# A change to a kernel

A Trainium2 kernel in raw Bass. Each change is traced through the code before it is run; then its result is given, and at the end why.

## The inputs

From the reference program:

~~~python
kernel_name = 'mk_gps_d2_gnn_r32_aa2be9'
~~~

The reference program's inputs, by name, type and shape:

~~~text
x: float32 [3125, 256]
src: int32 [50000]
dst: int32 [50000]
edge_type_8: int32 [50000]
L0_gnn_weight: float32 [8, 256, 256]
L0_gnn_h_bias: float32 [256]
L0_gnn_loop_weight: float32 [256, 256]
L0_mix_t: float32 [4]
L0_mix_w_qkv: float32 [256, 384]
L0_mix_mem_kv: float32 [2, 4, 32, 4]
L0_mix_w_out: float32 [128, 256]
L0_mix_b_out: float32 [256]
L0_mix_g_out: float32 [256]
L0_mix_g_pre: float32 [256]
L0_ffn_Wg: float32 [256, 8]
L0_ffn_bg: float32 [8]
L0_ffn_bias: float32 [8]
L0_ffn_W1: float32 [8, 256, 512]
L0_ffn_b1: float32 [8, 512]
L0_ffn_W2: float32 [8, 512, 256]
L0_ffn_b2: float32 [8, 256]
L1_gnn_comps: float32 [3, 8, 4]
L1_gnn_bases: float32 [3, 4, 256, 256]
L1_gnn_roots: float32 [3, 256, 256]
L1_gnn_biases: float32 [3, 256]
L1_mix_w_qkv: float32 [256, 1536]
L1_mix_w_out: float32 [512, 256]
L1_mix_b_out: float32 [256]
L1_ffn_Wr: float32 [256, 8]
L1_ffn_br: float32 [8]
L1_ffn_ln_g: float32 [8, 256]
L1_ffn_ln_b: float32 [8, 256]
L1_ffn_W1: float32 [8, 256, 1024]
L1_ffn_b1: float32 [8, 1024]
L1_ffn_W2: float32 [8, 1024, 256]
L1_ffn_b2: float32 [8, 256]
~~~

## The kernel

This version passes the check below. Parts that the changes do not touch are left out, as marked.

~~~python
import concourse.bass as bass
from concourse import mybir
from contextlib import ExitStack
F32 = mybir.dt.float32
I32 = mybir.dt.int32
ALU = mybir.AluOpType
ACT = mybir.ActivationFunctionType
X = mybir.AxisListType.X
NODES, D = 3125, 256
P = 125
T = NODES // P
U = 5
TI = T // U
KC = D // 128
R = 8
EDGES = 50000
EC = EDGES // P
GROUP = 256
GROUPS = (EDGES + T * (GROUP - 1)) // GROUP
GS = 4
GROUPS = -(-GROUPS // GS) * GS
GU = 8
GR = GROUPS // GU
CH = GROUP // 128
COLS = GROUPS * CH
OS = 8
OL = 7
PADC = 3 * OS * CH
NE = 8
SLOT = 256
SLOTS = (2 * NODES + NE * (SLOT - 1)) // SLOT
SLOTS += SLOTS % 2
EPS = 1e-5
SCU = 8
HEAD = 8
HEAD_DMA = 16
class Chain:
    def __init__(self, eng, sem):
        self.eng, self.sem, self.n, self.base = eng, sem, 0, 0
    def __call__(self, ins):
        self.step(ins)
        self.wait()
    def step(self, ins):
        ins.then_inc(self.sem, 1)
        self.n += 1
    def wait(self):
        self.eng.wait_ge(self.sem, self.n)
    def loop(self, i, steps):
        self.base = self.n
        self.n = self.base + i * steps
    def end(self, rounds, steps):
        self.n = self.base + rounds * steps
def gps_block(nc, x_in, src, dst, etype, w0, hb0, wl0, t0, wqkv0, memkv, wout0, bout0, gout0, gpre0,
# ... lines 54 to 56 left out
    with ctx:
        def sb(name, shape, dt=F32):
            return ctx.enter_context(nc.sbuf_tensor(name, shape, dt))
        def sem(name):
            return ctx.enter_context(nc.semaphore(name))
        def dram(name, shape, dt=F32):
            return nc.dram_tensor(name, shape, dt, kind="Internal").ap()
# ... lines 64 to 68 left out
        xn = sb("xn", [P, T, D])
# ... lines 70 to 77 left out
        G = sb("G", [128, GS, CH, D])
# ... lines 79 to 94 left out
        SA = [accb[0:P, EC * n:EC * (n + 1)] for n in range(9)]
# ... lines 96 to 139 left out
        va = sm[0:P, 32:32 + T]
# ... lines 141 to 153 left out
        mv = tmpb[0:P, 4096 + 6 * T:4096 + 8 * T].rearrange("p (t n) -> p t n", n=2)
# ... lines 155 to 170 left out
        pb = [ctx.enter_context(nc.psum_tensor(f"pb{i}", [128, 512], F32)) for i in range(8)]
# ... lines 172 to 182 left out
        s_bn = sem("s_bn")
        s_sq = sem("s_sq")
        s_ln = sem("s_ln")
# ... lines 186 to 239 left out
        s_cmbd = sem("s_cmbd")
# ... lines 241 to 251 left out
        def row(ap, n=128):
            return ap.partition_broadcast(n)
# ... lines 254 to 258 left out
        NEV = [0, 0, 0, 0, 0, 0]
# ... lines 260 to 262 left out
        PASSES = {}
        def tile_pass(name, nk, blocks):
            k = len(PASSES)
            inst = dict(k=k, nk=nk, blocks=blocks, ev=[NEV[j] for j in range(len(blocks))],
                        blk=sum(len(q["blocks"]) * T for q in PASSES.values()))
            for j in range(len(blocks)):
                NEV[j] += T
            PASSES[name] = inst
# ... lines 271 to 275 left out
        tile_pass("gnn1", KC, w_hx + w_loop)
        tile_pass("gnn2", KC, w_hx + w_loop)
        tile_pass("gate1", KC, [(wg[:, 1, :, :], "v")])
        HSTN = {"gnn0": 0, "gnn1": 1, "gnn2": 2}
        def xT_copy(copy, name, s):
            nk = PASSES[name]["nk"]
            copy(xT[:, s, 0:nk, :], pb[6 + s % 2][:, 0:nk * P].rearrange("p (k n) -> p k n", n=P)).then_inc(s_xT, 1)
        def xT_free(eng, name, i, s):
            q = PASSES[name]
            eng.wait_ge(s_trn, HEAD + q["k"] * T + i * U + s + 1)
            eng.wait_ge(s_blk, HEAD + q["blk"] + len(q["blocks"]) * U * i)
        def pass_act(act, name, source, evac=None, func=ACT.Copy, ready=None):
            q = PASSES[name]
            k0, nk, nb = q["k"] * T, q["nk"], len(q["blocks"])
            with act.Fori(0, TI) as i:
                act.wait_ge(s_trn, HEAD + k0 + i * U)
                if ready:
# ... lines 293 to 295 left out
                for s in range(U):
# ... lines 297 to 300 left out
                    for j, (_, e) in enumerate(q["blocks"]):
                        if e == "a":
                            act.wait_ge(s_blk, HEAD + q["blk"] + nb * t + j + 1)
                            evac(act, i, s, j)
        def pass_pe(pe, name, weights=None):
            q = PASSES[name]
            k0, nk, nb = q["k"] * T, q["nk"], len(q["blocks"])
            def transposes(i, s):
                t = i * U + s
                pe.wait_ge(s_stg, k0 + t + 1)
                if s >= 2:
                    pe.wait_ge(s_xT, HEAD + k0 + t - 1)
                else:
                    pe.wait_ge(s_xT, HEAD + k0 + i * U)
                for k in range(nk):
                    last = nc.tensor.transpose(pb[6 + s % 2][:, P * k:P * (k + 1)],
                                               stage[:, s, 128 * k:128 * (k + 1)], ident[0:P, 0:P])
                last.then_inc(s_trn, 1)
            with pe.Fori(0, TI) as i:
                transposes(i, 0)
                for s in range(U):
                    if s + 1 < U:
                        transposes(i, s + 1)
                    t = i * U + s
                    pe.wait_ge(s_xT, HEAD + k0 + t + 1)
                    for j, (w, _) in enumerate(q["blocks"]):
                        if weights is not None and s == 0 and j < 4:
                            pe.wait_ge(s_cmb, weights + j + 1)
                        pe.wait_ge(s_eva[j], HEAD + q["ev"][j] + t)
                        n = w.shape[2]
                        for k in range(nk):
                            last = nc.tensor.matmul(pb[j][0:P, 0:n], xT[:, s, k, :], w[:, k, :],
                                                    start=(k == 0), stop=(k == nk - 1))
                        last.then_inc(s_blk, 1)
        def pass_dve(dve, name, evac):
            q = PASSES[name]
            nb = len(q["blocks"])
            def blocks(i, s):
                for j, (_, e) in enumerate(q["blocks"]):
                    if e == "v":
                        dve.wait_ge(s_blk, HEAD + q["blk"] + nb * (i * U + s) + j + 1)
                        evac(dve, i, s, j)
            with dve.Fori(0, TI) as i:
                for s in range(U):
                    if nb > 1:
                        blocks(i, s)
                        continue
                    xT_free(dve, name, i, s)
                    xT_copy(nc.vector.tensor_copy, name, s)
                    if s:
                        blocks(i, s - 1)
                if nb == 1:
                    blocks(i, U - 1)
        def hx_free(eng, name, i, s):
            n = HSTN[name]
            per = (3, 2)[s % 2]
            eng.wait_ge(s_hst[s % 2], HEAD_DMA + 16 * (n * per * TI + per * i + s // 2))
        def hx_copy(eng, name, copy):
            def evac(e, i, s, j):
                hx_free(e, name, i, s)
                copy(hst[:, s % 2, 2 * j:2 * j + 2, :], pb[j][0:P, :].rearrange("p (a d) -> p a d", d=D))\
                    .then_inc(s_eva[j], 1)
            return evac
        def hx_store(sp, name):
            q = PASSES[name]
            with sp.Fori(0, TI) as i:
                for s in range(U):
                    for j in range(4):
                        sp.wait_ge(s_eva[j], HEAD + q["ev"][j] + i * U + s + 1)
                        sp.sem_inc(s_turn_sp, 1)
                    sp.dma_start(hx_v[bass.ds(i * U + s, 1), :, :, :].rearrange("a p r d -> (a p) r d"),
                                 hst[:, s % 2, :, :]).then_inc(s_hst[s % 2], 16)
        def hx_done(eng, name):
            n = HSTN[name] + 1
            for z, per in enumerate((3, 2)):
                eng.wait_ge(s_hst[z], HEAD_DMA + 16 * n * per * TI)
        H = [f0_w1.shape[2], f1_w1.shape[2]]
        MW = [(f0_w1, f0_b1, f0_w2, f0_b2, None, None), (f1_w1, f1_b1, f1_w2, f1_b2, f1_g, f1_b)]
        wreg = [tmpb, accb]
        NLOAD = [2, 4]
        gnnb = [accb[:, 4096:6144], tmpb[:, 0:2048]]
        def gnn_weights_sp(sp, n):
            for k in range(KC):
                sp.dma_start(gnnb[n][:, 1024 * k:1024 * (k + 1)].rearrange("p (b n) -> p b n", b=4),
                             bases[n].rearrange("b (k p) n -> k p b n", p=128)[k]).then_inc(s_w1l, 16)
                sp.dma_start(wcat[:, k, R * D:], roots[n].rearrange("(k p) n -> k p n", p=128)[k]).then_inc(s_w1l, 16)
        def mw1(n, z):
            return wreg[z][:, 0:2 * H[n]].rearrange("p (k h) -> p k h", k=KC)
        def mw2(n, z):
            return wreg[z][:, 2048:2048 + 2 * H[n]].rearrange("p (j d) -> p j d", d=D)
        def moe_sp(sp, n):
            w1, b1, w2, b2, g, b = MW[n]
            HC = H[n] // 128
            sp.wait_ge(s_rt, 2 * n + 2)
            def store(i, z):
                sp.wait_ge(s_mo[z], HEAD + n * SLOTS // 2 + i + 1)
                sp.dma_start(ys_d.rearrange("(m a p) d -> m p a d", p=128, a=2)[bass.ds(2 * i + z, 1)]
                             .rearrange("m p a d -> (m p) a d"), ysb[z]).then_inc(s_ys[z], 16)
            def load_rows(i, z):
                sp.dma_start(xsr[z], xs_d.rearrange("(m a p) d -> m p a d", p=128, a=2)[bass.ds(2 * i + z, 1)]
                             .rearrange("m p a d -> (m p) a d")).then_inc(s_ml[z], 16)
            def load_first(i, z, rows=True):
                e = sp.value_load(eidr[0:1, n, bass.ds(2 * i + z, 1)], min_val=0, max_val=NE - 1)
                sp.dma_start(mw1(n, z), w1[bass.ds(e, 1)].rearrange("a (k p) h -> (a p) k h", p=128)).then_inc(s_mw1[z], 16)
                if rows:
                    load_rows(i, z)
                sp.dma_start(par[0:HC, z, :], b1[bass.ds(e, 1)].rearrange("a (j p) -> (a j) p", p=128)).then_inc(s_ml[z], 16)
                if g is not None:
                    for m, v in enumerate((g, b)):
                        sp.dma_start(par[HC + 2 * m:HC + 2 * m + 2, z, :],
                                     v[bass.ds(e, 1)].rearrange("a (j p) -> (a j) p", p=128)).then_inc(s_ml[z], 16)
            def load_second(i, z):
                e = sp.value_load(eidr[0:1, n, bass.ds(2 * i + z, 1)], min_val=0, max_val=NE - 1)
                sp.dma_start(mw2(n, z), w2[bass.ds(e, 1)].rearrange("a (j p) d -> (a p) j d", p=128)).then_inc(s_mw2[z], 16)
                sp.dma_start(b2c[:, z, :], b2[bass.ds(e, 1)].rearrange("a d -> (a d)").partition_broadcast(128))\
                    .then_inc(s_mw2[z], 16)
            for z in range(2):
                load_first(0, z, rows=False)
                load_second(0, z)
            for s in range(U):
                sp.wait_ge(s_dst[s], 32 * TI * (n + 1))
            for z in range(2):
                load_rows(0, z)
            with sp.Fori(0, SLOTS // 2 - 1) as i:
                for z in range(2):
                    sp.wait_ge(s_mh, HEAD + (0, SLOTS * (H[0] // 128))[n] + HC * (2 * i + z + 1))
                    load_first(i + 1, z)
                    store(i, z)
                    load_second(i + 1, z)
            for z in range(2):
                store(SLOTS // 2 - 1, z)
        def bins(engine, first):
            return nc.values_load_multi_w_load_instructions(binr[0:1, bass.ds(first, GU)], [engine],
                                                            min_val=0, max_val=T - 1,
                                                            skip_runtime_bounds_check_because="a count of the T - 1 "
                                                            "tiles after the first")[1]
        def groups(eng, body, first=0):
            with eng.Fori(first, GR) as i:
                for u in range(GU):
                    body(i, u)
            for u in range(GROUPS % GU):
                body(GR, u)
        def groups_beside(eng, n, body, beside):
            for u in range(GU):
                body(0, u)
                beside(0, u, True, False)
            with eng.Fori(1, T) as i:
                for u in range(GU):
                    body(i, u)
                    beside(i, u, True, n == 1)
            if n == 1:
                for u in range(GU):
                    beside(T, u, False, True)
            groups(eng, body, T)
        def gather_pool(pool, n):
# ... lines 456 to 469 left out
            groups(pool, rows)
        def rounds(eng, body):
            body(0, 0, True)
            with eng.Fori(0, (TI - 1) // 2) as i:
                body(2 * i + 1, 1, False)
                body(2 * i + 2, 0, False)
        def dispatch_pool(pool, n):
            g = nc.gpsimd
            pool.wait_ge(s_rt, 2 * n + 1)
            def body(i, z, first):
                for m in range(2):
                    g.tensor_copy(mix[:, z, m, :], pwi[:, m, bass.ds(i * U, U)]).then_inc(s_dix, 1)
                pool.wait_ge(s_dix, 2 * (n * TI + i) + 2)
                for s in range(U):
                    pool.wait_ge(s_dsp, n * T + i * U + s + 1)
                    if not first:
                        pool.sem_inc(s_turn, 1)
                        pool.wait_ge(s_dst[s], 32 * (n * TI + i))
                        pool.sem_inc(s_turn, 1)
                    for m in range(2):
                        g.indirect_dma_start(xs_d, bass.IndirectOffsetOnAxis(mix[:, z, m, s:s + 1], axis=0),
                                             stage[:, s, :], None).then_inc(s_dst[s], 16)
            rounds(pool, body)
        def combine_pool(pool, n):
            g = nc.gpsimd
            for z in range(2):
                pool.wait_ge(s_ys[z], HEAD_DMA + 16 * SLOTS // 2 * (n + 1))
            def body(i, z, first):
                for m in range(2):
                    g.tensor_copy(mix[:, z, m, :], pwi[:, m, bass.ds(i * U, U)]).then_inc(s_cix, 1)
                pool.wait_ge(s_cix, 2 * (n * TI + i) + 2)
                for s in range(U):
                    if not first:
                        pool.wait_ge(s_cmbd, HEAD + n * T + (i - 1) * U + s + 1)
                        pool.sem_inc(s_turn, 1)
                    for m in range(2):
                        g.indirect_dma_start(yg[:, s, m, :], None, ys_d,
                                             bass.IndirectOffsetOnAxis(mix[:, z, m, s:s + 1], axis=0))\
                            .then_inc(s_cg[s], 16)
            rounds(pool, body)
        def prefix_pe(pe, n, operand):
            pe.wait_ge(s_v2p, operand)
            nc.tensor.matmul(pb[7][0:P, 0:n], tri[0:P, 0:P], tot[:, 0:n], start=True, stop=True)
            nc.tensor.matmul(pb[6][0:P, 0:n], ones[0:P, 0:P], tot[:, 0:n], start=True, stop=True).then_inc(s_q, 1)
        def gather_pe(pe, n):
            banks = 4 if n == 0 else 2
            def invert_t(g, q):
                if not isinstance(g, int) or g > 0:
                    pe.wait_ge(s_oC, g)
                for c in range(CH):
                    last = nc.tensor.transpose(pb[2][0:P, 128 * c:128 * (c + 1)], ohs[q][:, c, :], ident[:, :])
                last.then_inc(s_oT, 1)
            tiles = []
            def invert_m(g, z, b, first=False):
                if not first:
                    pe.wait_ge(s_iv, g)
                for c in range(CH):
                    last = nc.tensor.matmul(pb[3][:, R * c:R * (c + 1)], ohT[:, z, c, :],
                                            cnt[:, bass.ds(b, 1), :].rearrange("p a r -> p (a r)"), start=True, stop=True)
                last.then_inc(s_iP, 1)
# ... lines 530 to 563 left out
            def beside(i, u, now, late):
                k = (n - 1) * T + i
                if now and u == 1:
                    pe.wait_ge(s_kst, k + 1)
                    for c in range(KC):
                        last = nc.tensor.transpose(pb[7][:, P * c:P * (c + 1)], stage[:, 0, 128 * c:128 * (c + 1)],
                                                   ident[0:P, 0:P])
                    last.then_inc(s_ktr, 1)
                if late and u in (3, 4):
                    pe.wait_ge(s_kkk, HEAD + i)
                    pe.wait_ge(s_kev, HEAD + i)
                    for h in (2 * (u - 3), 2 * (u - 3) + 1):
                        last = nc.tensor.matmul(pb[6][:, 128 * h:128 * (h + 1)], vt[:, 128 * h:128 * (h + 1)],
                                                kt[:, 128 * h:128 * (h + 1)], start=False, stop=False,
                                                skip_group_check=True)
                    if u == 4:
                        last.then_inc(s_dt, 1)
                if now and n == 1 and u in (3, 4, 5, 6):
                    if u == 3:
                        pe.wait_ge(s_kxT, k + 1)
                    pe.wait_ge((s_kkk, s_kev)[(u - 3) // 2], HEAD + i)
                    c, kv = (u - 3) % 2, (u - 3) // 2
                    last = nc.tensor.matmul(pb[4 + kv][0:P, :], xT[:, 0, c, :], wkv[:, c, 512 * kv:512 * (kv + 1)],
                                            start=(c == 0), stop=(c == KC - 1))
                    if c == KC - 1:
                        last.then_inc(s_kmm, 1)
                if now and n == 2 and u == 3:
                    pe.wait_ge(s_kxT, k + 1)
                    pe.wait_ge(s_kev, HEAD + k)
                    for c in range(KC):
                        last = nc.tensor.matmul(pb[3][0:P, 0:D], xT[:, 0, c, :], P1v[:, c, :],
                                                start=(c == 0), stop=(c == KC - 1))
                    last.then_inc(s_kmm, 1)
            groups_beside(pe, n, sums, beside)
        def moe_pe(pe, n):
            HC = H[n] // 128
            NL = 16 * NLOAD[n]
# ... lines 601 to 603 left out
            def transposes(i, z):
                pe.wait_ge(s_ml[z], b0 + NL * (i + 1))
                pe.wait_ge(s_mx, HEAD + n * SLOTS + 2 * i + z)
                for k in range(KC):
                    for a in range(2):
                        nc.tensor.transpose(pb[7][:, 256 * k + 128 * a:256 * k + 128 * (a + 1)],
                                            xsr[z][:, a, 128 * k:128 * (k + 1)], ident[:, :])
                nc.tensor.transpose(pb[6][:, 0:np_], par[0:np_, z, :], ident[0:np_, 0:np_]).then_inc(s_mt, 1)
            def tile(i, z, ahead):
                pe.wait_ge(s_mx, HEAD + n * SLOTS + 2 * i + z + 1)
                pe.wait_ge(s_mw1[z], 16 * (n * SLOTS // 2 + i + 1))
                for j in range(HC):
                    h0 = hb + HC * (2 * i + z) + j
                    pe.wait_ge(s_ma, HEAD + (h0 - 3 if j >= 4 else h0 - j))
                    for k in range(KC):
                        last = nc.tensor.matmul(pb[j % 4][:, 0:SLOT], mw1(n, z)[:, k, 128 * j:128 * (j + 1)],
# ... lines 620 to 639 left out
        def moe_act(act, n):
            HC = H[n] // 128
# ... lines 642 to 645 left out
            act.wait_ge(s_rt, 2 * n + 1)
            def body(i, z, first):
                for s in range(U):
                    if not first:
                        act.wait_ge(s_dst[s], 32 * (n * TI + i))
                    ac.activation(stage[:, s, :], xn[:, bass.ds(i * U + s, 1), :].rearrange("p a d -> p (a d)"),
                                  ACT.Copy).then_inc(s_dsp, 1)
            rounds(act, body)
            with act.Fori(0, SLOTS // 2) as i:
                for z in range(2):
                    for j in range(HC):
# ... lines 657 to 659 left out
                        ac.activation(hT[:, j, :], pb[j % 4][:, 0:SLOT], (ACT.Relu, ACT.Gelu)[n],
                                      bias=parT[:, z, j:j + 1]).then_inc(s_ma, 1)
        def NEVQ(name, j=0):
            return PASSES[name]["ev"][j] + T
# ... lines 664 to 677 left out
        def prefix(dve, ch, n, size, shift, q):
            v = nc.vector
            dve.sem_inc(s_v2p, 1)
            dve.wait_ge(s_q, q)
            ch(v.tensor_scalar(tti[:, 0:n], pb[6][0:P, 0:n], float(size - 1), None, ALU.add))
            ch(v.tensor_scalar(tti[:, 0:n], tti[:, 0:n], shift, None, ALU.arith_shift_right))
            ch(v.tensor_copy(tt[:, 0:n], tti[:, 0:n]))
            ch(v.tensor_tensor_scan(bs[:, 0:n], ones[0:P, 0:n], tt[:, 0:n], 0.0, ALU.mult, ALU.add))
            ch(v.tensor_tensor(bs[:, 0:n], bs[:, 0:n], tt[:, 0:n], ALU.subtract))
            ch(v.scalar_tensor_tensor(off[:, 0:n], bs[:, 0:n], float(size), pb[7][0:P, 0:n], ALU.mult, ALU.add))
# ... lines 688 to 703 left out
            def stage_round(to, array, i, count):
                v.tensor_copy(to[:, :], array[:, bass.ds(i * GU * CH, GU * CH)]).then_inc(s_col, 1)
                dve.wait_ge(s_col, count)
            def invert(g, q):
                dve.wait_ge(s_iP, HEAD + g + 1)
                for c in range(CH):
                    k = q * CH + c
                    last = v.scalar_tensor_tensor(tq[:, c, :], iota[:, 0:R], typs[:, k:k + 1], pb[3][:, R * c:R * (c + 1)],
                                                  ALU.is_equal, ALU.mult, accum_out=invs[:, k:k + 1])
                last.then_inc(s_iv, 1)
            def keep(i):
                v.tensor_copy(inv[:, bass.ds(i * GU * CH, GU * CH)], invs[:, :])
# ... lines 716 to 753 left out
            def beside(i, u, now, late):
                k = (n - 1) * T + i
                if now and n == 2 and u == 4:
                    dve.wait_ge(s_kmm, HEAD + 2 * T + i + 1)
                    xt = x[:, bass.ds(i, 1), :].rearrange("p a d -> p (a d)")
                    v.tensor_tensor(xt, pb[3][0:P, 0:D], xt, ALU.add).then_inc(s_kev, 1)
                if late and u == 0:
                    dve.wait_ge(s_sqk, 2 * i)
                    v.tensor_reduce(var[:, 8:16], sqv[:, 512:1024].rearrange("p (h d) -> p h d", d=64), X, ALU.add)\
                        .then_inc(s_kss, 1)
                    dve.wait_ge(s_kss, HEAD + 3 * i - 1)
                    v.tensor_scalar(var, var, 1.0 / 64, EPS, ALU.mult, ALU.add).then_inc(s_kss, 1)
                if late and u == 1:
                    dve.wait_ge(s_krt, i)
                    v.reciprocal(var, var).then_inc(s_krc, 1)
                    dve.wait_ge(s_krc, 2 * i - 1)
                    v.tensor_tensor(rkv, var[:, 0:8], var[:, 8:16], ALU.mult).then_inc(s_krc, 1)
                    dve.wait_ge(s_krc, 2 * i)
                    dve.wait_ge(s_dt, HEAD + i - 1)
                    v.tensor_tensor(kt.rearrange("p (h d) -> p h d", d=64),
                                    pb[4][0:P, :].rearrange("p (h d) -> p h d", d=64),
                                    rkv.unsqueeze(2).to_broadcast([P, 8, 64]), ALU.mult).then_inc(s_kkk, 1)
                if now and n == 1 and u == 6:
                    dve.wait_ge(s_sqk, 2 * i + 1)
                    v.tensor_reduce(var[:, 0:8], sqv[:, 0:512].rearrange("p (h d) -> p h d", d=64), X, ALU.add)\
                        .then_inc(s_kss, 1)
# ... lines 780 to 783 left out
        def gather_act(act, n):
            ac = nc.scalar
            def ahead(g, u):
                act.wait_ge(s_oT, g + 6)
                last = ac.activation(ohT[:, (u + 1) % 2, :, :], pb[2][0:P, 0:CH * 128].rearrange("p (c e) -> p c e", e=128),
                                     ACT.Copy)
                if not isinstance(g, int) or -2 <= g < GROUPS - 2:
                    q = (u + 2) % OS
                    for c in range(CH):
                        last = ac.activation(ohs[q][:, c, :], ohs[q][:, c, :], ACT.Copy,
                                             scale=invs[:, q * CH + c:q * CH + c + 1])
                last.then_inc(s_oC, 1)
            def beside(i, u, now, late):
                k = (n - 1) * T + i
                if late and u == 0:
                    act.wait_ge(s_kmm, HEAD + 2 * i)
                    act.wait_ge(s_dt, HEAD + i - 1)
                    ac.activation(vt, pb[5][0:P, :], ACT.Copy).then_inc(s_kev, 1)
                if now and u == 0:
                    act.wait_ge(s_ktr, HEAD + k)
                    ac.activation(stage[:, 0, :], xn[:, bass.ds(i, 1), :].rearrange("p a d -> p (a d)"), ACT.Copy)\
                        .then_inc(s_kst, 1)
                if late and u == 1:
                    act.wait_ge(s_kss, HEAD + 3 * i)
                    ac.activation(var, var, ACT.Sqrt).then_inc(s_krt, 1)
                if now and u == 2:
                    act.wait_ge(s_ktr, HEAD + k + 1)
                    act.wait_ge(s_kmm, HEAD + (2 * i if n == 1 else 2 * T + i))
                    ac.activation(xT[:, 0, :, :], pb[7][:, 0:KC * P].rearrange("p (k n) -> p k n", n=P), ACT.Copy)\
                        .then_inc(s_kxT, 1)
                if now and n == 1 and u in (5, 7):
                    kv = (u - 5) // 2
                    act.wait_ge(s_kmm, HEAD + 2 * i + kv + 1)
                    act.wait_ge(s_kss, HEAD + 3 * i)
                    ac.activation(sqv[:, 512 * kv:512 * (kv + 1)], pb[4 + kv][0:P, :], ACT.Square).then_inc(s_sqk, 1)
            if n == 1:
                for g in range(-5, 0):
                    ahead(g, g)
                groups_beside(act, n, lambda i, u: ahead(i * GU + u, u), beside)
            else:
                with act.Fori(0, T) as i:
                    for u in range(GU):
                        beside(i, u, True, False)
        def statistics(dve, i):
            for s in range(U):
                t = i * U + s
                last = nc.vector.bn_stats(bst[:, bass.ds(t, 1), :].rearrange("p a n -> p (a n)"),
                                          x[:, bass.ds(t, 1), :].rearrange("p a d -> p (a d)"))
            last.then_inc(s_bn, 1)
        def moe_dve(dve, ch, n):
            v = nc.vector
            name = ("gate0", "gate1")[n]
            HC = H[n] // 128
            gb = gatb[:, 3, :]
            if n == 0:
                ch(v.tensor_tensor(gb, gatb[:, 0, :], gatb[:, 1, :], ALU.add))
            else:
                ch(v.tensor_copy(gb, gatb[:, 2, :]))
            def evac(e, i, s, j):
                v.tensor_tensor(lg[:, bass.ds(i * U + s, 1), :].rearrange("p a e -> p (a e)"), pb[0][0:P, 0:NE], gb,
                                ALU.add).then_inc(s_eva[0], 1)
            pass_dve(dve, name, evac)
            dve.wait_ge(s_eva[0], HEAD + NEVQ(name))
            lj = lg[:, :, :].unsqueeze(2).to_broadcast([P, T, NE, NE])
            le = lg[:, :, :].unsqueeze(3).to_broadcast([P, T, NE, NE])
            ch.step(v.tensor_tensor(big, lj, le, ALU.is_gt))
            ch(v.tensor_tensor(big2, lj, le, ALU.is_equal))
            ch(v.tensor_tensor(big2, big2, ltm[:, :, :].unsqueeze(1).to_broadcast([P, T, NE, NE]), ALU.mult))
            ch(v.tensor_tensor(big, big, big2, ALU.add))
            ch(v.tensor_reduce(rk[:, :, :], big, X, ALU.add))
            for m in range(2):
                ch(v.tensor_scalar(sel[:, m], rk[:, :, :], float(m), None, ALU.is_equal))
            ch(v.tensor_tensor(sel[:, 2], sel[:, 0], sel[:, 1], ALU.add))
            for m in range(2):
                ch(v.tensor_tensor(rk[:, :, :], sel[:, m], lg[:, :, :], ALU.mult))
                ch(v.tensor_reduce(pw[:, m, :], rk[:, :, :], X, ALU.add))
            v.tensor_tensor(pw[:, 1, :], pw[:, 1, :], pw[:, 0, :], ALU.subtract).then_inc(s_v2a, 1)
            dve.wait_ge(s_a2v, 3 + n)
            ch(v.tensor_scalar(pw[:, 0, :], pw[:, 1, :], 1.0, None, ALU.add))
            ch(v.reciprocal(pw[:, 0, :], pw[:, 0, :]))
# ... lines 864 to 884 left out
            def operands(i, z):
                t = n * SLOTS + 2 * i + z
                dve.wait_ge(s_mt, t + 1)
                np_ = HC + (4 if n else 0)
                v.tensor_copy(parT[:, z, 0:np_], pb[6][:, 0:np_]).then_inc(s_mp, 1)
                dve.wait_ge(s_mp, t + 1)
# ... lines 891 to 898 left out
            def outputs(i, z):
                dve.wait_ge(s_my[z], HEAD + n * SLOTS // 2 + i + 1)
                dve.wait_ge(s_ys[z], HEAD_DMA + 16 * (n * SLOTS // 2 + i))
                v.tensor_tensor(ysb[z], pb[4 + z][:, :].rearrange("p (a d) -> p a d", d=D),
                                b2c[:, z, :].unsqueeze(1).to_broadcast([128, 2, D]), ALU.add).then_inc(s_mo[z], 1)
# ... lines 904 to 912 left out
            with dve.Fori(0, TI) as i:
                for s in range(U):
                    t = i * U + s
                    dve.wait_ge(s_cg[s], 32 * (n * TI + i + 1))
                    xt = x[:, bass.ds(t, 1), :].rearrange("p a d -> p (a d)")
                    v.scalar_tensor_tensor(xt, yg[:, s, 0, :], pw[:, 0, bass.ds(t, 1)], xt, ALU.mult, ALU.add)\
                        .then_inc(s_cm1, 1)
                    dve.wait_ge(s_cm1, n * T + t + 1)
                    v.scalar_tensor_tensor(xt, yg[:, s, 1, :], pw[:, 1, bass.ds(t, 1)], xt, ALU.mult, ALU.add)\
                        .then_inc(s_cmbd, 1)
                if n == 0:
                    dve.wait_ge(s_cmbd, HEAD + (i + 1) * U)
                    dve.sem_inc(s_turn_dve, 1)
                    statistics(dve, i)
            dve.wait_ge(s_cmbd, HEAD + (n + 1) * T)
        block = ctx.enter_context(nc.Block())
        @block.sync
        def _(sp):
# ... lines 931 to 943 left out
                sp.dma_start(wg[:, 1, k, :], f1_wr.rearrange("(k p) n -> k p n", p=128)[k]).then_inc(s_par, 16)
            sp.dma_start(gpre[:, :], gpre0.rearrange("(k p) -> p k", p=128), allow_slow_non_contiguous=True).then_inc(s_par, 16)
            for h in range(4):
                sp.dma_start(memk[:, 32 * h:32 * h + 32], memkv[0, h].rearrange("d m -> m d"), allow_slow_non_contiguous=True).then_inc(s_par, 16)
                sp.dma_start(memv[:, 32 * h:32 * h + 32], memkv[1, h].rearrange("d m -> m d"), allow_slow_non_contiguous=True).then_inc(s_par, 16)
            sp.dma_start(wo0[:, :], wout0).then_inc(s_par, 16)
            for n, a in enumerate((hb0, bout0, gout0, biases[0], biases[1], bout1)):
                sp.dma_start(bc[:, n, :], row(a)).then_inc(s_par, 16)
            for n in range(2):
                sp.dma_start(compb[:, n, :], row(comps[n].rearrange("r b -> (r b)"))).then_inc(s_par, 16)
            for n, a in enumerate((f0_bg, f0_bias, f1_br)):
                sp.dma_start(gatb[:, n, :], row(a, P)).then_inc(s_par, 16)
            for n in range(SLOTS // 4):
                sp.dma_start(xs_z[n], zeros).then_inc(s_zd, 16)
            hx_store(sp, "gnn0")
            for z in range(2):
                sp.wait_ge(s_sct[z], 16 * SCU * (EC // (2 * SCU)))
            sp.dma_start(recs[:, :, :], rec_v).then_inc(s_recl, 16)
            sp.wait_ge(s_ln, 2 * T)
            gnn_weights_sp(sp, 0)
            moe_sp(sp, 0)
            sp.wait_ge(s_ln, 3 * T)
            for k in range(KC):
                sp.dma_start(wq1[:, k, :], wqkv1.rearrange("(k p) n -> k p n", p=128)[k][:, 0:512]).then_inc(s_wm, 16)
            sp.dma_start(wo1, wout1.rearrange("(j p) n -> p j n", p=128)).then_inc(s_wm, 16)
            hx_store(sp, "gnn1")
            sp.wait_ge(s_blk, HEAD + PASSES["gnn2"]["blk"])
            for k in range(KC):
                sp.dma_start(wkv[:, k, :], wqkv1.rearrange("(k p) n -> k p n", p=128)[k][:, 512:1536]).then_inc(s_wm, 16)
            sp.wait_ge(s_v2p, 9)
            gnn_weights_sp(sp, 1)
            hx_store(sp, "gnn2")
            moe_sp(sp, 1)
            for n in range(TI):
                sp.wait_ge(s_cmbd, HEAD + T + U * (n + 1))
                sp.dma_start(out_v[:, U * n:U * (n + 1), :], x[:, U * n:U * (n + 1), :]).then_inc(s_out, 16)
            sp.wait_ge(s_out, 16 * TI)
        @block.gpsimd
        def _(pool):
            ch = Chain(pool, s_pool)
# ... lines 984 to 1019 left out
            def scatter(i, first):
                for z in range(2):
                    c = i * 2 * SCU + z * SCU
                    if not first:
                        pool.wait_ge(s_sct[z], 16 * SCU * i)
                    g.tensor_copy(scix[:, z, :], posi[:, bass.ds(c, SCU)]).then_inc(s_cst, 1)
                    g.tensor_copy(scrc[:, z, :, :], rec[:, bass.ds(c, SCU), :]).then_inc(s_cst, 1)
                    pool.wait_ge(s_cst, 4 * i + 2 * z + 2)
                    pool.sem_inc(s_turn, 1)
                    for m in range(SCU):
                        g.indirect_dma_start(rec_d, bass.IndirectOffsetOnAxis(scix[:, z, m:m + 1], axis=0),
                                             scrc[:, z, m, :], None).then_inc(s_sct[z], 16)
# ... lines 1032 to 1050 left out
            def done(ins):
                ins.then_inc(s_q, 1)
# ... lines 1053 to 1105 left out
        def _(act):
            ac = nc.scalar
            def square(src_, dst_):
                ac.activation(dst_, src_, ACT.Square).then_inc(s_sq, 1)
            for m in (s_xT, s_eva[1], s_eva[3], s_ma, s_kev):
                act.sem_inc(m, HEAD)
            RA = [0]
            def root(o, count=None):
                act.wait_ge(s_rsv, (RA[0] if count is None else count) + 1)
                ac.activation(o, o, ACT.Sqrt).then_inc(s_rsa, 1)
                if count is None:
                    RA[0] += 1
            def normed(n):
                return lambda i: act.wait_ge(s_ln, n * T + (i + 1) * U)
            def tsrc(a):
                return lambda t: a[:, bass.ds(t, 1), :].rearrange("p a d -> p (a d)")
            root(va)
            act.wait_ge(s_ln, T)
            square(xn[:, :, :], tmp)
            root(r0)
# ... lines 1126 to 1141 left out
            pass_act(act, "gnn1", tsrc(xn), hx_copy(act, "gnn1", lambda o, i: ac.activation(o, i, ACT.Copy)),
                     ready=normed(2))
            hx_done(act, "gnn1")
            act.wait_ge(s_v2p, 9)
            gather_act(act, 1)
# ... lines 1147 to 1149 left out
            gather_act(act, 2)
            root(va)
            pass_act(act, "gate1", tsrc(xn), ready=normed(3))
            moe_act(act, 1)
        @block.vector
        def _(dve):
            ch = Chain(dve, s_vec)
            v = nc.vector
            AX = X
            def bt(a, n):
                return a.unsqueeze(2).to_broadcast([a.shape[0], a.shape[1], n])
            def btm(a, n):
                return a.unsqueeze(1).to_broadcast([a.shape[0], n, a.shape[1]])
            RS = [0]
            def rsq(o, scale, eps, lo=None, mul=1.0, count=None):
                k = RS[0] if count is None else count
                if lo is None:
                    v.tensor_scalar(o, o, scale, eps, ALU.mult, ALU.add).then_inc(s_rsv, 1)
                else:
                    v.tensor_scalar(o, o, lo, None, ALU.max).then_inc(s_rsv, 1)
                dve.wait_ge(s_rsa, k + 1)
                ch(v.reciprocal(o, o))
                if mul != 1.0:
                    ch(v.tensor_scalar(o, o, mul, None, ALU.mult))
                if count is None:
                    RS[0] += 1
            def ln(n, counted=False):
                if not counted:
                    with dve.Fori(0, TI) as i:
                        statistics(dve, i)
                dve.wait_ge(s_bn, (TI + 1) * n + TI)
                for t in range(T):
                    last = v.bn_aggr(mv[:, t, :], bst[:, t, :])
                last.then_inc(s_bn, 1)
                dve.wait_ge(s_bn, (TI + 1) * (n + 1))
                ch(v.tensor_copy(va, mv[:, :, 1]))
                rsq(va, 1.0, EPS)
                with dve.Fori(0, TI) as i:
                    for s in range(U):
                        t = i * U + s
                        v.tensor_scalar(xn[:, bass.ds(t, 1), :].rearrange("p a d -> p (a d)"),
                                        x[:, bass.ds(t, 1), :].rearrange("p a d -> p (a d)"),
                                        mv[:, bass.ds(t, 1), 0:1].rearrange("p a c -> p (a c)"), va[:, bass.ds(t, 1)],
                                        ALU.subtract, ALU.mult).then_inc(s_ln, 1)
                dve.wait_ge(s_ln, T * (n + 1))
            for m in [s_eva[0], s_eva[2], s_eva[4], s_eva[5], s_acc, s_mx, s_cmbd, s_kss, s_kkk] + s_mo:
                dve.sem_inc(m, HEAD)
            dve.wait_ge(s_edge, 48)
            dve.wait_ge(s_const, 2)
            dst_f, typ_f, bin_f, posf, t1, t2, gof = SA[3], SA[4], SA[5], SA[6], SA[7], SA[8], SA[1]
            ch.step(v.tensor_copy(dst_f, SA[1].bitcast(I32)))
            ch.step(v.tensor_copy(typ_f, SA[2].bitcast(I32)))
            ch(v.tensor_copy(t2, SA[0].bitcast(I32)))
            ch(v.tensor_scalar(t1.bitcast(I32), dst_f, 4195.0, None, ALU.mult))
            ch(v.tensor_scalar(t1.bitcast(I32), t1.bitcast(I32), 19, None, ALU.arith_shift_right))
            ch(v.tensor_copy(bin_f, t1.bitcast(I32)))
            ch.step(v.scalar_tensor_tensor(rec[:, :, 0], typ_f, float(NODES), t2, ALU.mult, ALU.add))
            ch.step(v.scalar_tensor_tensor(rec[:, :, 1].bitcast(F32), bin_f, -float(P), dst_f, ALU.mult, ALU.add))
            ch.step(v.tensor_copy(rec[:, :, 2].bitcast(F32), typ_f))
            ch.step(v.tensor_copy(rec[:, :, 3].bitcast(F32), typ_f))
            one_c = t2
            ch.wait()
            ch(v.memset(one_c, 1.0))
            S0, S1 = SA[0], SA[1]
            spare = [SA[0], SA[1], SA[2], SA[7], SA[6]]
            with dve.Fori(0, TI) as i:
                ch.loop(i, U)
                for s in range(U):
# ... lines 1218 to 1220 left out
                    ch.step(v.tensor_scalar(spare[s], bin_f, iota[0:P, bass.ds(b, 1)], 0.0, ALU.is_equal, ALU.add,
                                            accum_out=tot[:, bass.ds(b, 1)]))
            ch.end(TI, U)
            ch.wait()
            prefix(dve, ch, T, GROUP, 8, 1)
            masks, counts = [SA[2].bitcast(I32), SA[7].bitcast(I32)], [SA[1], SA[0]]
            with dve.Fori(0, TI) as i:
                ch.loop(i, 3 * U)
                done = ch.n
                def mask(s, need):
                    if need is not None:
                        dve.wait_ge(s_vec, done + need)
                    ch.step(v.tensor_scalar(masks[s % 2], bin_f, iota[0:P, bass.ds(i * U + s, 1)], None, ALU.is_equal))
                def count(s, need):
                    dve.wait_ge(s_vec, done + need)
                    ch.step(v.tensor_tensor_scan(counts[s % 2], one_c, masks[s % 2], off[:, bass.ds(i * U + s, 1)],
                                                 ALU.mult, ALU.add))
                def place(s, need):
                    dve.wait_ge(s_vec, done + need)
                    dve.sem_inc(s_turn_dve, 1)
                    ch.step(v.copy_predicated(posf, masks[s % 2], counts[s % 2]))
# ... lines 1242 to 1280 left out
            v.memset(vv[:, :, 128:129], 1.0).then_inc(s_v2p, 1)
            def gnn_evac(name, bias=None, qkv=False):
                hx = hx_copy(dve, name, v.tensor_copy)
                n = HSTN[name]
                def evac(e, i, s, j):
                    t = i * U + s
                    if j < 4:
                        return hx(e, i, s, j)
                    at = acc[:, bass.ds(t, 1), :].rearrange("p a d -> p (a d)")
                    if j == 4:
                        b = bc[0:P, bias, :] if bias is not None else None
                        if b is None:
                            v.tensor_scalar(at, pb[4][0:P, 0:D], 1.0, None, ALU.mult).then_inc(s_eva[4], 1)
                        else:
                            v.tensor_tensor(at, pb[4][0:P, 0:D], b, ALU.add).then_inc(s_eva[4], 1)
                        return
                    v.tensor_scalar(tmp[:, bass.ds(t, 1), :].rearrange("p a d -> p (a d)"), pb[5][0:P, 0:D],
                                    r0[:, bass.ds(t, 1)], None, ALU.mult)
                    v.tensor_scalar(vv[:, bass.ds(t, 1), 0:128].rearrange("p a d -> p (a d)"), pb[5][0:P, D:384],
                                    r0[:, bass.ds(t, 1)], None, ALU.mult).then_inc(s_eva[5], 1)
                return evac
# ... lines 1302 to 1308 left out
            ch(v.tensor_reduce(q4, qv, AX, ALU.max))
            v.tensor_tensor(qv, qv, q4b, ALU.subtract).then_inc(s_v2a, 1)
            dve.wait_ge(s_q, 2)
            ch(v.tensor_reduce(mcol, pb[7][:, 0:P + 4], AX, ALU.max))
            v.tensor_scalar(dg, ident[:, :], mcol, None, ALU.mult).then_inc(s_v2p, 1)
            dve.wait_ge(s_q, 3)
            v.tensor_tensor(memk[:, :], memk[:, :], pb[6][0:4, 0:128], ALU.subtract)
            v.tensor_tensor(kv, kv, btm(pb[6][0:P, 0:128], T), ALU.subtract).then_inc(s_v2a, 1)
            dve.wait_ge(s_a2v, 1)
            ch(v.tensor_reduce(q4, qv, AX, ALU.add))
# ... lines 1319 to 1327 left out
            def mix0_evac(e, i, s, j):
                v.tensor_tensor(tmp[:, bass.ds(i * U + s, 1), :].rearrange("p a d -> p (a d)"), pb[0][0:P, 0:D],
                                bc[0:P, 1, :], ALU.add).then_inc(s_eva[0], 1)
            ch(v.tensor_tensor(x[:, :, :], x[:, :, :], xn[:, :, :], ALU.add))
            pass_dve(dve, "mix0", mix0_evac)
            dve.wait_ge(s_eva[0], HEAD + NEVQ("mix0"))
            dve.sem_inc(s_v2a, 1)
            dve.wait_ge(s_sq, 2)
            ch(v.tensor_reduce(va, xn[:, :, :], AX, ALU.add))
            rsq(va, 1.0, 0.0, 1e-24, D ** 0.5)
            ch(v.tensor_tensor(tmp, tmp, bt(va, D), ALU.mult))
            ch(v.tensor_tensor(tmp, tmp, btm(bc[0:P, 2, :], T), ALU.mult))
            ch(v.tensor_tensor(x[:, :, :], x[:, :, :], tmp, ALU.add))
            ch(v.tensor_tensor(x[:, :, :], x[:, :, :], btm(bc[0:P, 0, :], T), ALU.add))
            dve.wait_ge(s_recl, 16)
            ch.step(v.tensor_copy(gid[:, :], recs[:, :, 0]))
            ch.step(v.tensor_copy(typ[:, 0:COLS], recs[:, :, 2].bitcast(F32)))
            ch.step(v.tensor_copy(dstl[:, 0:COLS], recs[:, :, 1].bitcast(F32)))
            ch.step(v.tensor_tensor(toh, recs[:, :, 3:4].bitcast(F32).to_broadcast([128, COLS, R]),
                                    btm(iota[:, 0:R], COLS), ALU.is_equal))
            ch.wait()
            v.memset(cnt[:, :, :], 0.0).then_inc(s_srt, 1)
            gather_dve(dve, 0)
            dve.wait_ge(s_acc, HEAD + GROUPS)
            ch(v.scalar_tensor_tensor(x[:, :, :], acc, 0.5 ** 0.5, x[:, :, :], ALU.mult, ALU.add))
            ch(v.tensor_scalar(cnt[:, :, :], cnt[:, :, :], 1.0, None, ALU.max))
            ch(v.reciprocal(cnt[:, :, :], cnt[:, :, :]))
            ln(1)
            moe_dve(dve, ch, 0)
            ln(2, counted=True)
            pass_dve(dve, "gnn1", gnn_evac("gnn1", bias=3))
            dve.wait_ge(s_eva[4], HEAD + PASSES["gnn2"]["ev"][4])
            dve.wait_ge(s_wm, 16 * (2 * KC + 1))
            ch(v.memset(zer, 0.0))
            wv = wkv.rearrange("p k (h d) -> p k h d", d=64)
            mh = sm[:, 256:256 + 32].rearrange("p (k h) -> p k h", k=KC)
            for k in range(KC):
                ch(v.tensor_reduce(mh[:, k, :], wv[:, k], AX, ALU.add))
                ch(v.tensor_scalar(mh[:, k, :], mh[:, k, :], 1.0 / 64, None, ALU.mult))
                ch(v.tensor_tensor(wv[:, k], wv[:, k], mh[:, k, :].unsqueeze(2).to_broadcast([128, 16, 64]), ALU.subtract))
            dve.sem_inc(s_v2p, 1)
            ch(v.tensor_tensor(x[:, :, :], x[:, :, :], btm(bc[0:P, 5, :], T), ALU.add))
            dve.wait_ge(s_dot, 1)
            gather_dve(dve, 1)
            dve.wait_ge(s_acc, HEAD + 2 * GROUPS)
            dve.wait_ge(s_dot, 2)
            v.tensor_tensor(dT[:, :, :], pb[6][:, :].rearrange("p (j c) -> p j c", j=4), btm(bmask1[:, :], 4), ALU.mult)\
                .then_inc(s_v2p, 1)
            relation_weights(dve, ch, 1)
            pass_dve(dve, "gnn2", gnn_evac("gnn2", bias=4))
            dve.wait_ge(s_eva[4], HEAD + NEV[4])
            dve.wait_ge(s_q, 7 + 6)
# ... lines 1380 to 1391 left out
_INS = ['x', 'src', 'dst', 'edge_type_8', 'L0_gnn_weight', 'L0_gnn_h_bias', 'L0_gnn_loop_weight', 'L0_mix_t',
# ... lines 1393 to 1397 left out
def kernel(**inputs):
    import numpy as _np
    import concourse.bacc as _bacc
    from concourse import mybir as _mybir
    from concourse.bass_utils import run_bass_kernel_spmd as _run
    nc = _bacc.Bacc("TRN2", target_bir_lowering=False, num_devices=1)
    arrays, args = {}, []
    for name in _INS:
        a = _np.ascontiguousarray(inputs[name])
        arrays[f"in_{name}_dram"] = a
        args.append(nc.dram_tensor(f"in_{name}_dram", a.shape, _mybir.dt.from_np(a.dtype), kind="ExternalInput").ap())
    args.append(nc.dram_tensor("out_dram", (3125, 256), _mybir.dt.float32, kind="ExternalOutput").ap())
# ... lines 1410 to 1413 left out
~~~

## The check

Each version is built for the chip and then run in the instruction-level simulator with its race detector on. The run must end, and the outputs must be finite and agree with the reference within bounds. A version can fail by a data race, a semaphore race, a deadlock, NaN or inf, wrong values, a read of memory that it has not written, or a refusal by the build. The simulator fills memory that was never written with NaN and refuses most reads of bytes that still belong to an earlier tile. The race detector takes semaphore waits and drains, with what follows from them, as order. Queue order serves between TensorE's matmuls and transposes, except in the row-tile case below; on another engine it does not order a compute instruction's write after an earlier compute instruction's read, whatever the distance. It also counts as data races, when nothing orders them, two engines on one PSUM bank and 32-partition quadrant, reads included; two matmuls from different row tiles of one tiling mode into one bank and quadrant; and two Pool instructions in which different Q7 cores both read or both write the same 16 partitions, the cores being counted from each operand's start partition. A wait on an engine's compute instruction covers its earlier compute instructions. Most reads of SBUF or PSUM bytes last written under another tensor's name are refused, padding included.

## Change 1, to the kernel above

~~~diff
--- before.py
+++ after.py
@@ -332,7 +332,7 @@
                             last = nc.tensor.matmul(pb[j][0:P, 0:n], xT[:, s, k, :], w[:, k, :],
                                                     start=(k == 0), stop=(k == nk - 1))
                         last.then_inc(s_blk, 1)
-        def pass_dve(dve, name, evac):
+        def pass_dve(dve, name, evac, ahead=None):
             q = PASSES[name]
             nb = len(q["blocks"])
             def blocks(i, s):
@@ -340,7 +340,7 @@
                     if e == "v":
                         dve.wait_ge(s_blk, HEAD + q["blk"] + nb * (i * U + s) + j + 1)
                         evac(dve, i, s, j)
-            with dve.Fori(0, TI) as i:
+            def round_(i):
                 for s in range(U):
                     if nb > 1:
                         blocks(i, s)
@@ -351,6 +351,12 @@
                         blocks(i, s - 1)
                 if nb == 1:
                     blocks(i, U - 1)
+            with dve.Fori(0, TI - 1 if ahead else TI) as i:
+                if ahead:
+                    ahead(i + 1)
+                round_(i)
+            if ahead:
+                round_(TI - 1)
         def hx_free(eng, name, i, s):
             n = HSTN[name]
             per = (3, 2)[s % 2]
@@ -824,6 +830,15 @@
                 with act.Fori(0, T) as i:
                     for u in range(GU):
                         beside(i, u, True, False)
+        def normalise(dve, n):
+            def body(i):
+                for s in range(U):
+                    t = i * U + s
+                    nc.vector.tensor_scalar(xn[:, bass.ds(t, 1), :].rearrange("p a d -> p (a d)"),
+                                            x[:, bass.ds(t, 1), :].rearrange("p a d -> p (a d)"),
+                                            mv[:, bass.ds(t, 1), 0:1].rearrange("p a c -> p (a c)"), va[:, bass.ds(t, 1)],
+                                            ALU.subtract, ALU.mult).then_inc(s_ln, 1)
+            return body
         def statistics(dve, i):
             for s in range(U):
                 t = i * U + s
@@ -842,7 +857,7 @@
             def evac(e, i, s, j):
                 v.tensor_tensor(lg[:, bass.ds(i * U + s, 1), :].rearrange("p a e -> p (a e)"), pb[0][0:P, 0:NE], gb,
                                 ALU.add).then_inc(s_eva[0], 1)
-            pass_dve(dve, name, evac)
+            pass_dve(dve, name, evac, normalise(dve, n * 2 + 1))
             dve.wait_ge(s_eva[0], HEAD + NEVQ(name))
             lj = lg[:, :, :].unsqueeze(2).to_broadcast([P, T, NE, NE])
             le = lg[:, :, :].unsqueeze(3).to_broadcast([P, T, NE, NE])
@@ -1184,14 +1199,11 @@
                 dve.wait_ge(s_bn, (TI + 1) * (n + 1))
                 ch(v.tensor_copy(va, mv[:, :, 1]))
                 rsq(va, 1.0, EPS)
-                with dve.Fori(0, TI) as i:
-                    for s in range(U):
-                        t = i * U + s
-                        v.tensor_scalar(xn[:, bass.ds(t, 1), :].rearrange("p a d -> p (a d)"),
-                                        x[:, bass.ds(t, 1), :].rearrange("p a d -> p (a d)"),
-                                        mv[:, bass.ds(t, 1), 0:1].rearrange("p a c -> p (a c)"), va[:, bass.ds(t, 1)],
-                                        ALU.subtract, ALU.mult).then_inc(s_ln, 1)
-                dve.wait_ge(s_ln, T * (n + 1))
+                normalise(dve, n)(0)
+                if n == 0:
+                    with dve.Fori(1, TI) as i:
+                        normalise(dve, n)(i)
+                    dve.wait_ge(s_ln, T)
             for m in [s_eva[0], s_eva[2], s_eva[4], s_eva[5], s_acc, s_mx, s_cmbd, s_kss, s_kkk] + s_mo:
                 dve.sem_inc(m, HEAD)
             dve.wait_ge(s_edge, 48)
@@ -1355,7 +1367,7 @@
             ln(1)
             moe_dve(dve, ch, 0)
             ln(2, counted=True)
-            pass_dve(dve, "gnn1", gnn_evac("gnn1", bias=3))
+            pass_dve(dve, "gnn1", gnn_evac("gnn1", bias=3), normalise(dve, 2))
             dve.wait_ge(s_eva[4], HEAD + PASSES["gnn2"]["ev"][4])
             dve.wait_ge(s_wm, 16 * (2 * KC + 1))
             ch(v.memset(zer, 0.0))
~~~

### Trace

1. The diff, hunk by hunk.
 - `pass_dve` gains `ahead`. The loop body becomes `round_`, and with `ahead` the loop runs TI - 1 trips of `ahead(i + 1)` then `round_(i)`, followed by `round_(TI - 1)`.
 - `normalise(dve, n)` is new. It reads x, mv and va, writes xn and increments s_ln. Its `n` does not enter the body.
 - In `moe_dve` the gate pass carries `normalise(dve, n * 2 + 1)`.
 - In `ln`, only round 0 is normalised at once, except for n == 0. The wait `s_ln >= T*(n+1)` goes for n > 0.
 - The gnn1 pass carries `normalise(dve, 2)`.

2. Constants: P = 125, T = 25, U = 5, TI = 5. One `normalise` round adds 5 to s_ln. After `ln(0)` s_ln is 25, after layer 1 it is 50, and after layer 2 it should be 75.

3. Coverage of rounds. `ln` issues round 0. The loop gives i = 0: `ahead(1)`, `round_(0)`; i = 2: `ahead(3)`, `round_(2)`; i = 3: `ahead(4)`, `round_(3)`; then `round_(4)` alone. Each of the rounds 0 to 4 is normalised exactly once, so the totals stay 25 per layer.

4. Is any instruction reading va or mv before they are written? `ch(v.tensor_copy(va, mv[:, :, 1]))` and the closing reciprocal in `rsq` both wait on s_vec, and mv is covered by the s_bn wait. Later rounds read the same values. The operands are SBUF tensors and [P, 1] scalars as before, so legality is unchanged.

5. Does the gate0 pass still flow? ScalarE's `normed` waits for `n * T + (i + 1) * U`; for layer 1 that would be 30 at i = 0, which `ln(1)` supplies. Whether gate0 uses `normed(1)` is left out; gate1's `normed(3)` is printed. At i = 0 VectorE issues `ahead(1)`, reaching 35, before blocking in `xT_free`. At i = 3 it reaches 50. Round i never needs normalised rows later than those already issued, so this pass has no cycle in the printed lines.

6. Does the removed s_ln wait leave x, mv or va open to an early overwrite in gate0? After the pass, `dve.wait_ge(s_eva[0], HEAD + NEVQ(name))` waits for the last evacuation on VectorE, and under the check this covers earlier VectorE instructions, the normalisations included. Where lg lies relative to mv is left out, so overlap there is not judged.

7. SyncE at layer 1: `sp.wait_ge(s_ln, 2 * T)` needs 50 before `gnn_weights_sp(sp, 0)`. Gate0 stores nothing through hst, so VectorE can reach 50 by itself with PE and ScalarE. SyncE then runs `moe_sp(sp, 0)` and comes to `sp.wait_ge(s_ln, 3 * T)`, that is 75.

8. Layer 2. `ln(2, counted=True)` now leaves s_ln at 50 + 5 = 55. The gnn1 pass starts on VectorE with i = 0: `ahead(1)` brings it to 60, then `round_(0)` begins. The next normalisation, `ahead(2)`, lies after the whole of `round_(0)`.

9. What does `round_(0)` need? gnn1 has the hx blocks plus the loop block, so nb > 1 and `blocks(0, s)` runs for s = 0 to 4. The hx evacuations are `hx_copy`, on VectorE or ScalarE, and each first calls `hx_free`:
 `eng.wait_ge(s_hst[s % 2], HEAD_DMA + 16 * (n * per * TI + per * i + s // 2))`.
 For gnn1 n = 1. At s = 0: 16 + 16*(15) = 256, met once gnn0's 15 even-slot stores are done. At s = 1: 16 + 16*10 = 176, met by gnn0's odd stores. At s = 2: 16 + 16*(15 + 0 + 1) = 272, which needs gnn1's own first store from slot 0.

10. Who issues that store? `hx_store(sp, "gnn1")` on SyncE, and in the SyncE program it stands after `sp.wait_ge(s_ln, 3 * T)` and the wq1/wo1 loads. SyncE waits for 75 while s_ln is 60. No printed line issues gnn1's stores elsewhere; `moe_sp` does not touch s_hst.

11. Might the hx blocks all be evacuated by ScalarE, letting VectorE move on? The tags of `w_hx` are left out, but the HEAD increments of s_eva[0] to s_eva[3], two by VectorE and two by ScalarE, suggest that both engines hold hx blocks. The tag does not matter. If ScalarE held the blocked evacuation of t = 2, its s_eva[j] would not advance, and PE at t = 3 waits `pe.wait_ge(s_eva[j], HEAD + q["ev"][j] + t)`. VectorE's block 4 of t = 3 then waits on s_blk without end. Either way `round_(0)` cannot reach s = 4, and `ahead(2)` is never issued.

12. Was this cycle closed in the version before? There `ln(2)` issued all five rounds before the gnn1 pass, so s_ln reached 75 without any gnn1 store, and SyncE went on to `hx_store`. The moved normalisation is what joins the two waits: VectorE (round 0, s = 2 or 3) on s_hst or s_blk, SyncE on s_ln = 75, and s_ln on VectorE.

13. Could the earlier slack in hst save it? There are two slots, `hst[:, s % 2, ...]`, and s_hst counts in steps of 16 per store. Gnn0's last values are 256 and 176, and 272 needs one more increment. Slack of two tiles does not stretch to the 20 tiles that VectorE would have to finish by the end of `round_(3)`, and `ahead(4)` requires at least rounds 0 to 2, tiles 0 to 14.

14. Remaining place: gate1 with `normalise(dve, 3)`. The call `ln(3)` lies in left-out lines; the printed SyncE program has no s_ln wait of 4*T. Nothing there is reached first.

15. Weighing. The race questions in steps 4 and 6 close on printed waits, apart from lg's unseen placement. The cycle in steps 9 to 12 depends on counts alone and arises on every schedule. The forecast is that the run stops in gnn1's first round, with SyncE held at s_ln 75 against 60.

Verdict before the run: it deadlocks (chance of passing: 3 in 100).

### Result

The version deadlocked.

~~~text
DeadlockException: Deadlock detected!
simulate(): machine quiescent with 7 timeline(s) still parked — deadlock:
  Core 0: SP waits for DVE, DVE waits for SP.
  The program has branches, so an instruction said to be still to come may never run.
  Core 0: SP is stuck at I-427 (DMACopy, kernel.py:982): s_ln (Sem113) is 60 and must be >= 75. DVE I-8594 (TensorScalarPtr, kernel.py:837) adds 1 on each pass of its loop, and DVE is stuck in that loop at I-8789; 14 more instructions would add to it.
  Core 0: DVE is stuck at I-8789 (TensorCopy, kernel.py:367): s_hst0 (Sem124) is 256 and must be >= 272. SP I-453 (DMACopy, kernel.py:377) would add 16, but comes 12 instructions after I-427, where SP is stuck; 5 more instructions would add to it.
  Core 0: PE is stuck at I-3268 (EventSemaphore, just before kernel.py:332): s_xT (Sem116) is 86 and must be >= 87. DVE I-10881 (TensorCopy, kernel.py:282) would add 1, but comes 722 instructions after I-8789, where DVE is stuck; 19 more instructions would add to it.
  Core 0: ACT is stuck at I-5501 (Activation, kernel.py:1157): s_hst0 (Sem124) is 256 and must be >= 272. SP I-453 (DMACopy, kernel.py:377) would add 16, but comes 12 instructions after I-427, where SP is stuck; 5 more instructions would add to it.
  Core 0: PL is stuck at I-1659 (EventSemaphore, just after kernel.py:512): s_hst0 (Sem124) is 256 and must be >= 496. SP I-453 (DMACopy, kernel.py:377) would add 16, but comes 12 instructions after I-427, where SP is stuck; 5 more instructions would add to it.
~~~

## Trying a fix

Steps 8 to 12 found it: SP holds at s_ln 60 of 75, while DVE and ACT hold at s_hst0 256 of 272. The repair must free gnn1's stores from that wait; this one keeps it before the wq1 and wo1 loads, whose bytes likely overlap mv.

~~~diff
--- before.py
+++ after.py
@@ -978,9 +978,9 @@
             gnn_weights_sp(sp, 0)
             moe_sp(sp, 0)
+            hx_store(sp, "gnn1")
             sp.wait_ge(s_ln, 3 * T)
             for k in range(KC):
                 sp.dma_start(wq1[:, k, :], wqkv1.rearrange("(k p) n -> k p n", p=128)[k][:, 0:512]).then_inc(s_wm, 16)
             sp.dma_start(wo1, wout1.rearrange("(j p) n -> p j n", p=128)).then_inc(s_wm, 16)
-            hx_store(sp, "gnn1")
             sp.wait_ge(s_blk, HEAD + PASSES["gnn2"]["blk"])
             for k in range(KC):
~~~

Each store waits only on s_eva, so s_hst0 reaches 272 and the pass goes on to s_ln 75. The loads now follow the stores. PE, ACT and DVE had all entered gnn1 with none of them issued, so no earlier s_wm wait needs them. The main risks are an unprinted consumer of s_wm and a race that the deadlock hid, such as lg against mv; neither seems likely. Chance of passing: 88 in 100.

The patched version passed the check.

The pass confirms that freeing gnn1's stores from the 3 * T wait cures the deadlock; the patched version was not run on a chip. It adds order: wq1 and wo1 are now issued after all 25 gnn1 stores, more order than the cycle itself demands. "whose bytes likely overlap mv" is a guess at left-out lines, which this order leaves untested. No other printed place needs the same mend.

## Why change 1 failed

The deciding rule comes from the code: a wait can be met only if none of the increments that it counts depends on what the waiting engine does after it. Before the change, `ln(2)` issued all five rounds ahead of the gnn1 pass, so the total of 75 needed no gnn1 store. A chip would hang too (not run there); the Trainium skill's page on debugging hangs lists unsatisfiable dependencies as a cause.

The trace in hindsight. The forecast of a deadlock was right, and for the real cause. Steps 8 to 10 decided it. Step 3's list leaves out i = 1, that is `ahead(2)` and `round_(1)`; its totals are right. Step 11 inferred the split of the blocks from the HEAD increments, since `w_hx` is left out; the message shows that both engines hold hx blocks, with a VectorE TensorCopy and a ScalarE Activation stuck on the same store. Step 12's "s = 2 or 3" narrows to s = 2, the even slot. Step 7 holds: SyncE had passed the 2 * T wait. Steps 5, 6 and 14 rested partly on left-out lines; the patched version keeps those moved rounds, and its pass settles them for the simulator only.

To carry over. When work is moved into a later pipelined loop, take every wait elsewhere on its semaphore's old total, and check whether the waiting engine must get past it before that loop can go round, counting the loop's buffer slots.
